# A change to a kernel

A Trainium2 kernel in raw Bass. Each change is traced through the code before it is run; then its result is given, and at the end why.

## The inputs

The reference program's inputs, by name, type and shape:

~~~text
x: float32 [4, 512, 256]
ctx_1024: float32 [4, 512, 256]
L0_xattn_Wq: float32 [256, 256]
L0_xattn_bq: float32 [256]
L0_xattn_Wk: float32 [256, 256]
L0_xattn_bk: float32 [256]
L0_xattn_Wv: float32 [256, 256]
L0_xattn_bv: float32 [256]
L0_xattn_Wo: float32 [256, 256]
L0_xattn_bo: float32 [256]
L0_ffn_w1: float32 [1024, 256]
L0_ffn_b1: float32 [1024]
L0_ffn_w2: float32 [256, 1024]
L0_ffn_b2: float32 [256]
~~~

## The kernel

This version passes the check below. Parts that the changes do not touch are left out, as marked.

~~~python
from contextlib import ExitStack
import numpy as np
import concourse.bass as bass
import concourse.mybir as mybir
F32 = mybir.dt.float32
BF16 = mybir.dt.bfloat16
I16 = mybir.dt.int16
I32 = mybir.dt.int32
ALU = mybir.AluOpType
ACT = mybir.ActivationFunctionType
AX = mybir.AxisListType
P = 128
NB, L, D = 4, 512, 256
H, DK = 16, 16
FF = 1024
NA = L // P
NC = D // P
NK = FF // P
TOPK = 6
NG = 2
GR = NB // NG * H
RE_E, IM_E, RE_O, IM_O = range(4)
NPART = 6
EPS = 1e-5
ABSENT = -3.0e38
SLOT = {0: 0, 3: 1, 2: 2, 1: 3}
# ... lines 27 to 32 left out
    def cos(f, n):
        return np.cos(theta * (np.multiply.outer(f, n) % L))
    def sin(f, n):
        return np.sin(theta * (np.multiply.outer(f, n) % L))
# ... lines 37 to 44 left out
    def im_even(n):
        rows = -c_even * sin(even, n)
        rows[0] = np.cos(np.pi * n) / L
        return rows
# ... lines 49 to 57 left out
def build(nc, x, ctx, wq_t, wkv_t, wo_t, bq, bkv, bo, w1_t, b1, w2_t, b2, c_forward, c_corr, c_out, c_eye, c_parts, out):
    es = ExitStack()
    with es:
        def sb(name, shape, dt=F32):
            return es.enter_context(nc.sbuf_tensor(name, shape, dt))
        def sem(name):
            return es.enter_context(nc.semaphore(name))
# ... lines 65 to 172 left out
        psum = es.enter_context(nc.psum_tensor("psum", [P, 8, L], F32))
        def bank(i):
            return psum[:, i, :]
        K_BANKS, Q_BANKS, A_BANKS = 0, 4, 6
        I_BANKS, O_BANKS, X_BANKS = 6, 2, 4
        M_BANKS = (A_BANKS, 0)
        H_BANKS, Y_BANKS, T_BANKS = 0, 4, 6
        def tile(m, j, back):
            return m - (back - j + NA - 1) // NA, (j - back) % NA, m * NA + (j - back)
        def t_bank(i):
            return bank(T_BANKS + i).bitcast(BF16)
        def x_bank(i):
            return bank(X_BANKS + i).bitcast(BF16)
        def rows(g):
            return slice(g * GR, (g + 1) * GR)
        s = {}
        for name in ("c_fwd_in", "wq_in", "wkv_in", "bias_in", "late_in", "b1_in", "b1_step", "b1_made", "s_full_made", "s_hi_made", "s_part_made", "s_mid_made", "aug_made", "w1_in", "w2_in", "x_in0", "x_in1", "x_in2", "x_in3", "c_in0", "c_in1", "c_in2", "c_in3",
# ... lines 190 to 197 left out
                     "stats2_made", "mv2_made", "xc_made", "xmax_made", "xv_made", "xve_made", "xr_made", "xraw_made", "xm_made", "xinv_made", "xscale_made", "xround", "xq_made", "b2_added",
                     "xt_done", "xt_copied", "h_done", "hid_made", "hss_made", "hmax_made", "hms_made", "hr_made", "hr127_made", "hm_made", "hinv_made", "hdeq_made",
                     "hscale_made", "hround", "hq_made", "ht_done", "ht_copied", "y_done", "y_made",
                     "stored"):
            s[name] = sem(name)
# ... lines 203 to 205 left out
        def by_heads(ap):
            return ap.rearrange("p f (h d) -> p f h d", d=DK)
        block = es.enter_context(nc.Block())
        @block.sync
        def _(sp):
# ... lines 211 to 231 left out
            for n in (2, 3):
                sp.wait_ge(s["cs_made"], n - 1)
                sp.dma_start(ctx_in[:, n % 2], ctx_v[:, n]).then_inc(s[f"c_in{n}"], 16)
            with sp.Fori(0, NB) as m:
                for j in range(NA):
                    sp.wait_ge(s["y_made"], m * NA + (j + 1))
                    sp.dma_start(out_v[:, m, j], res[:, m, j]).then_inc(s["stored"], 16)
            sp.wait_ge(s["stored"], 16 * NA * NB)
        LATE = 5 * 16
        @block.tensor
        def _(pe):
            def spectrum(dst, even, odd, c, done):
                cols = slice(c * P, (c + 1) * P)
                parts = dst.rearrange("q (k f) -> q k f", k=4)
                pe.matmul(parts[:, 0:2, 0:64], even[:, 0, cols], forward[:, 0:128].rearrange("p (k f) -> p k f", k=2),
                          start=True, stop=False)
                pe.matmul(parts[:, 0:2, 64:128], even[:, 1, cols], forward[:, 128:256].rearrange("p (k f) -> p k f", k=2),
                          start=False, stop=False)
                pe.matmul(dst[:, 256:512], odd[:, 0, cols], forward[:, 256:512], start=False, stop=False)
                pe.matmul(dst[:, 256:512], odd[:, 1, cols], forward[:, 512:768], start=False, stop=True).then_inc(done, 1)
            pe.wait_ge(s["c_fwd_in"], 16)
            def transform(n, between=None):
# ... lines 254 to 273 left out
            def kv_spectra(n, fam):
                if fam == 0:
                    pe.wait_ge(s["wkv_in"], 16)
                    pe.wait_ge(s["spec_copied"], n * 4 + 2)
                for part in range(2):
                    ft = 2 * fam + part
                    if n:
                        pe.wait_ge(s["kv_copied"], n * 4 - 3 + ft)
                    for c in range(NC):
                        mm = pe.matmul(bank(K_BANKS + ft), c_f[:, c, ft * P:(ft + 1) * P], wkv[:, c, :],
                                       start=(c == 0), stop=(c == NC - 1))
                    mm.then_inc(s["kv_done"], 1)
            def q_spectra(n, fam):
                if fam == 0:
                    pe.wait_ge(s["wq_in"], 16)
                    pe.wait_ge(s["spec_copied"], n * 4 + 4)
                if n:
                    pe.wait_ge(s["prod_used"], n * 2 - 1 + fam)
                for part in range(2):
                    ft = 2 * fam + part
                    for c in range(NC):
                        mm = pe.matmul(psum[:, Q_BANKS + fam, part * D:(part + 1) * D], x_f[:, c, ft * P:(ft + 1) * P],
                                       wq[:, c, :], start=(c == 0), stop=(c == NC - 1))
                mm.then_inc(s["q_done"], 1)
            def correlate(g):
                pe.wait_ge(s["cross_made"], g * 4 + 4)
                pe.wait_ge(s["late_in"], LATE)
                if g:
                    pe.wait_ge(s["kv_copied"], 4 * NB)
                for ft in range(4):
                    mm = pe.matmul(psum[0:GR, M_BANKS[g], :], cross[:, ft, rows(g)], to_corr[:, ft, :], start=(ft == 0), stop=(ft == 3))
                mm.then_inc(s["corr_done"], 1)
            def turn_g(g):
                pe.wait_ge(s["g_made"], g + 1)
                for a in range(NA):
                    mm = pe.transpose(psum[:, M_BANKS[g] + 1, a * GR:(a + 1) * GR], chosen[:, a * P:(a + 1) * P], eye[0:GR, 0:GR])
                mm.then_inc(s["g_t_done"], 1)
            def spectrum_g(g):
                pe.wait_ge(s["gs_made"], g * 2 + 2)
                gf = psum[:, M_BANKS[g], 0:4 * GR].rearrange("p (k n) -> p k n", k=4)
                r = rows(g)
                for part in range(2):
                    pe.matmul(gf[0:64, part, :], forward[:, part * 64:(part + 1) * 64], g_even[:, 0, r], start=True, stop=True)
                    pe.matmul(gf[64:128, part, :], forward[:, 128 + part * 64:128 + (part + 1) * 64], g_even[:, 1, r], start=True, stop=True)
                for part in range(2):
                    pe.matmul(gf[:, 2 + part, :], forward[:, 256 + part * P:256 + (part + 1) * P], g_odd[:, 0, r], start=True, stop=False)
                    mm = pe.matmul(gf[:, 2 + part, :], forward[:, 512 + part * P:512 + (part + 1) * P], g_odd[:, 1, r], start=False, stop=True)
                mm.then_inc(s["g_f_done"], 1)
            transform(0)
            transform(1)
            transform(2, between=lambda: correlate(0))
            turn_g(0)
            transform(3, between=lambda: spectrum_g(0))
            def inverse(n, c):
                if c == 0:
                    pe.wait_ge(s["out_re_made"], n + 1)
                    pe.wait_ge(s["out_im_made"], n + 1)
                if n:
                    pe.wait_ge(s["at_used"], n * 4 + (c - 3))
                else:
                    pe.wait_ge(s["g_f_copied"], 2)
                for ft in range(4):
                    fam, part = divmod(ft, 2)
                    mm = pe.matmul(psum[:, I_BANKS + c, fam * D:(fam + 1) * D], out_f[:, fam, part, c * P:(c + 1) * P],
                                   to_out[:, ft, :], start=(ft == 0), stop=(ft == 3))
                mm.then_inc(s["at_done"], 1)
            def project(n, half):
                if half == 0:
                    pe.wait_ge(s["at_used"], n * 4 + 2)
                for k in range(2):
                    a = 2 * half + k
                    for c in range(NC):
                        mm = pe.matmul(psum[:, O_BANKS + half, k * D:(k + 1) * D], out_t[:, c, SLOT[a], :], wo[:, c, :],
                                       start=(c == 0), stop=(c == NC - 1))
                mm.then_inc(s["at_done"], 1)
            def turn_x(n):
                pe.wait_ge(s["aug_made"], n + 1)
                pe.wait_ge(s["xq_made"], n + 1)
                if n:
                    pe.wait_ge(s["xt_copied"], n * 2)
                t = x_bank(0).rearrange("p (a c r) -> p a c r", a=NA, c=NC)
                for a in range(NA):
                    for c in range(NC):
                        pe.transpose(t[:, a, c, :], xq[:, a, c * P:(c + 1) * P], eye16[:])
                for a in range(NA):
                    mm = pe.transpose(x_bank(1)[0:NPART, a * P:(a + 1) * P], aug[:, a, :], eye16[:])
                mm.then_inc(s["xt_done"], 1)
            inverse(0, 0)
            inverse(0, 1)
            correlate(1)
            project(0, 0)
            project(0, 1)
            inverse(1, 0)
            inverse(1, 1)
            turn_g(1)
            spectrum_g(1)
            project(1, 0)
            project(1, 1)
            pe.wait_ge(s["consts"], 3)
            for n in (2, 3):
                inverse(n, 0)
                inverse(n, 1)
                turn_x(n - 2)
                project(n, 0)
                project(n, 1)
            def up(m, j, first=False):
                _, _, t = tile(m, j, 0)
                if j == 0:
                    pe.wait_ge(s["xt_copied"], m * 2 + 2)
                if not first or j >= 2:
                    pe.wait_ge(s["hid_made"], t - 1)
                for half in range(2):
                    cols = slice(half * L, (half + 1) * L)
                    dst = bank(H_BANKS + 2 * (j % 2) + half)
                    for c in range(NC):
                        pe.matmul(dst, xq_t[:, m, j, c, :], w1q[:, c, cols], start=(c == 0), stop=False)
                    mm = pe.matmul(dst, aug_t[:, m, j, :], b1_rows[:, cols], start=False, stop=True)
                mm.then_inc(s["h_done"], 1)
            def turn_h(m, j, first=False):
                m, j, t = tile(m, j, 2)
                pe.wait_ge(s["hq_made"], t + 1)
                if not first or j >= 2:
                    pe.wait_ge(s["ht_copied"], t - 1)
                for k in range(NK):
                    mm = pe.transpose(t_bank(j % 2)[:, k * P:(k + 1) * P], hq[:, j % 2, k * P:(k + 1) * P], eye16[:])
                mm.then_inc(s["ht_done"], 1)
            def down(m, j):
                m, j, t = tile(m, j, 3)
                pe.wait_ge(s["ht_copied"], t + 1)
                for k in range(NK):
                    mm = pe.matmul(psum[:, Y_BANKS + j % 2, 0:D], hq_t[:, j % 2, k, :], w2q[:, k, :],
                                   start=(k == 0), stop=(k == NK - 1))
                mm.then_inc(s["y_done"], 1)
            pe.wait_ge(s["w_quantised"], 2)
            pe.wait_ge(s["b1_made"], 1)
            pe.wait_ge(s["at_used"], 4 * NB)
            up(0, 0, True)
            up(0, 1, True)
            turn_x(2)
            up(0, 2, True)
            turn_h(0, 2, True)
            up(0, 3, True)
            pe.wait_ge(s["xt_copied"], 2 * NB - 2)
            down(0, 3)
            turn_h(0, 3, True)
            pe.wait_ge(s["y_made"], 1)
            turn_x(3)
            with pe.Fori(1, NB) as m:
                for j in range(NA):
                    up(m, j)
                    if j == 0:
                        pe.wait_ge(s["xt_copied"], 2 * NB)
                    down(m, j)
                    turn_h(m, j)
            down(NB, 0)
            turn_h(NB, 0)
            down(NB, 1)
            turn_h(NB, 1)
            down(NB, 2)
        @block.scalar
        def _(act):
            def copy_spectra(n, k):
                for c in range(NC):
                    act.wait_ge(s["spec_done"], n * 4 + (2 * k + c + 1))
                    act.copy((c_f, x_f)[k][:, c, :], bank(A_BANKS + c)).then_inc(s["spec_copied"], 1)
            def copy_kv(n, ft):
                act.wait_ge(s["kv_done"], n * 4 + (ft + 1))
                act.copy(kv_f[:, n, ft, :], bank(K_BANKS + ft)).then_inc(s["kv_copied"], 1)
            def exponents(g):
                act.wait_ge(s["neg_made"], g + 1)
                act.wait_ge(s["corr_copied"], g + 1)
                act.activation(expd[:], corr[:, 0:L], ACT.Exp, bias=neg_top[:, 0:1]).then_inc(s["exp_made"], 1)
            def copy_g(g):
                act.wait_ge(s["g_t_done"], g + 1)
                act.copy(g_t[:, :, rows(g)], psum[:, M_BANKS[g] + 1, 0:NA * GR].rearrange("p (a n) -> p a n", a=NA)).then_inc(s["g_t_copied"], 1)
            act.wait_ge(s["consts"], 1)
            act.activation(warm[:], half_neg[:, 0:1], ACT.Exp)
            for n in range(NB):
                copy_spectra(n, 0)
                if n:
                    copy_spectra(n, 1)
                for ft in range(4):
                    copy_kv(n, ft)
                if n == 0:
                    copy_spectra(n, 1)
                if n == 2:
                    exponents(0)
                    copy_g(0)
            def inverse_copy(n, c):
                act.wait_ge(s["at_done"], n * 4 + (c + 1))
                act.copy(pm[:, c], psum[:, I_BANKS + c, 0:2 * P]).then_inc(s["pm_copied"], 1)
            def centre(n):
                act.wait_ge(s["mv2_made"], n + 1)
                if n:
                    act.wait_ge(s["xround"], n)
                for a in range(NA):
                    ins = act.activation(xc[:, a, :], res[:, n, a, :], ACT.Identity, bias=mv[:, a, 0:1], scale=-1.0)
                ins.then_inc(s["xc_made"], 1)
            def copy_x(n):
                act.wait_ge(s["xt_done"], n + 1)
                act.copy(aug_t[:, n].rearrange("k a r -> k (a r)").bitcast(I32), x_bank(1)[0:NPART, 0:NA * P].bitcast(I32)).then_inc(s["xt_copied"], 1)
                act.copy(xq_t[:, n].rearrange("p a c r -> p (a c r)").bitcast(I32), x_bank(0).bitcast(I32)).then_inc(s["xt_copied"], 1)
            inverse_copy(0, 0)
            inverse_copy(0, 1)
            exponents(1)
            act.activation(warm[:], half_neg[:, 0:1], ACT.Gelu)
            inverse_copy(1, 0)
            inverse_copy(1, 1)
            copy_g(1)
            centre(0)
            for n in (2, 3):
                inverse_copy(n, 0)
                inverse_copy(n, 1)
                centre(n - 1)
                copy_x(n - 2)
            def gelu(m, j, first=False):
                _, _, t = tile(m, j, 0)
                act.wait_ge(s["h_done"], t + 1)
                if not first:
                    act.wait_ge(s["hq_made"], t - 3)
                hb = psum[:, H_BANKS + 2 * (j % 2):H_BANKS + 2 * (j % 2) + 2, :].rearrange("p k n -> p (k n)")
                act.activation(hid[j], hb, ACT.Gelu, scale=xdeq[:, m, j:j + 1]).then_inc(s["hid_made"], 1)
                act.wait_ge(s["hid_made"], t + 1)
                act.activation(hsquare, hid[j], ACT.Square, scale=FF ** -0.5, accum_out=hss[:, j:j + 1]).then_inc(s["hss_made"], 1)
            def copy_h(m, j, first=False):
                m, j, t = tile(m, j, 2)
                act.wait_ge(s["ht_done"], t + 1)
                if not first:
                    act.wait_ge(s["y_done"], t - 1)
                act.copy(hq_t[:, j % 2].rearrange("p k r -> p (k r)").bitcast(I32), t_bank(j % 2).bitcast(I32)).then_inc(s["ht_copied"], 1)
            gelu(0, 0, True)
            gelu(0, 1, True)
            copy_x(2)
            gelu(0, 2, True)
            copy_h(0, 2, True)
            gelu(0, 3, True)
            copy_h(0, 3, True)
            copy_x(3)
            with act.Fori(1, NB) as m:
                for j in range(NA):
                    gelu(m, j)
                    copy_h(m, j)
            copy_h(NB, 0)
            copy_h(NB, 1)
        @block.vector
        def _(dve):
            def normalise(n):
                for a in range(NA):
                    ins = dve.bn_stats(stats[:, a, :], res[:, n, a, :])
                ins.then_inc(s["stats_made"], 1)
                dve.wait_ge(s["stats_made"], n + 1)
                for a in range(NA):
                    ins = dve.bn_aggr(mv[:, a, :], stats[:, a, :])
                ins.then_inc(s["mv_made"], 1)
                dve.wait_ge(s["rstd_made"], n + 1)
                for a in range(NA):
                    ins = dve.tensor_scalar(xn[:, a, :], res[:, n, a, :], mv[:, a, 0:1], rstd[:, a:a + 1], ALU.subtract, ALU.mult)
                ins.then_inc(s["xn_made"], 1)
            def combine_x(n):
                dve.wait_ge(s["xn_made"], n + 1)
                dve.tensor_tensor(x_sum[:], xn[:, 0:2, :], xn[:, 2:4, :], ALU.add).then_inc(s["x_sum_made"], 1)
                if n:
                    dve.wait_ge(s["spec_done"], n * 4)
                dve.tensor_tensor(x_odd[:], xn[:, 0:2, :], xn[:, 2:4, :], ALU.subtract)
                dve.wait_ge(s["x_sum_made"], n + 1)
                dve.tensor_tensor(x_even[:, 0, :], x_sum[:, 0, :], x_sum[:, 1, :], ALU.add)
                dve.tensor_tensor(x_even[:, 1, :], x_sum[:, 0, :], x_sum[:, 1, :], ALU.subtract).then_inc(s["xs_made"], 1)
            def multiply(n):
                for fam in range(2):
                    q = psum[:, Q_BANKS + fam, :].rearrange("p (k d) -> p k d", k=2)
                    k_re, k_im = kv_f[:, n, 2 * fam, 0:D], kv_f[:, n, 2 * fam + 1, 0:D]
                    dve.wait_ge(s["q_done"], n * 2 + (fam + 1))
                    if fam == 0:
                        dve.scalar_tensor_tensor(q[0:1, 0, :], bq_row[:], float(L), q[0:1, 0, :], ALU.mult, ALU.add).then_inc(s["q_biased"], 1)
                        dve.wait_ge(s["kv_biased"], n + 1)
                        dve.wait_ge(s["q_biased"], n + 1)
                    dve.wait_ge(s["kv_copied"], n * 4 + (2 * fam + 2))
                    dve.tensor_tensor(prod[:, 0:2, :], q, kv_f[:, n, 2 * fam:2 * fam + 2, 0:D], ALU.mult)
                    dve.tensor_tensor(prod[:, 2, :], q[:, 1, :], k_re, ALU.mult)
                    dve.tensor_tensor(prod[:, 3, :], q[:, 0, :], k_im, ALU.mult).then_inc(s["prod_made"], 1)
                    dve.wait_ge(s["prod_made"], n * 2 + (fam + 1))
                    dve.tensor_reduce(prod_sum[:, fam, :, bass.ds(n * H, H)], prod[:].rearrange("p k (h d) -> p k h d", d=DK),
                                      AX.X, ALU.add).then_inc(s["prod_used"], 1)
                    dve.wait_ge(s["prod_used"], n * 2 + (fam + 1))
            dve.memset(half_neg[:], -0.5)
            dve.memset(eps[:], EPS)
            dve.memset(eps1[:], 1.0 + EPS)
            dve.memset(eps2[:], EPS * EPS)
            dve.memset(c127[:], 127.0)
            dve.memset(ones[:], 1.0)
            dve.memset(one_neg[:], -1.0).then_inc(s["consts"], 1)
            dve.memset(corr[:, L:L + 2], ABSENT).then_inc(s["consts"], 1)
            def sum_weights():
                for k, (w, arrived) in enumerate(((w1f, s["w1_in"]), (w2f, s["w2_in"]))):
                    dve.wait_ge(arrived, 16)
                    dve.tensor_reduce(wsum[:, k:k + 1], w[:], AX.X, ALU.add, apply_absolute_value=True).then_inc(s["wabs_made"], 1)
            def quantise_weights():
                dve.wait_ge(s["wtot_made"], 1)
                dve.tensor_scalar(wmean[:], wtot[:], 1.0 / (D * FF), 1e-5, ALU.mult, ALU.max).then_inc(s["wmean_made"], 1)
                dve.wait_ge(s["wmean_made"], 1)
                dve.tensor_scalar(wdeq[:], wmean[:], 1.0 / 127.0, None, ALU.mult).then_inc(s["wdeq_made"], 1)
                dve.wait_ge(s["wdeq_made"], 1)
                dve.reciprocal(winv[:], wdeq[:, 0:1])
                dve.reciprocal(wscale[:], wmean[:]).then_inc(s["wscale_made"], 1)
                dve.wait_ge(s["wscale_made"], 1)
                for k, (w, wq_) in enumerate(((w1f, w1q), (w2f, w2q))):
                    dve.tensor_scalar(wround, w[:], wscale[:, k:k + 1], 1.0, ALU.mult, ALU.min).then_inc(s["w_step"], 1)
                    dve.wait_ge(s["w_step"], k + 1)
                    dve.tensor_scalar(wq_[:].rearrange("p c n -> p (c n)"), wround, -1.0, None, ALU.max).then_inc(s["w_quantised"], 1)
                    dve.wait_ge(s["w_quantised"], k + 1)
            def part_b1():
                dve.wait_ge(s["b1_in"], 32)
                dve.tensor_copy(b1_part[:], b1_all[:]).then_inc(s["b1_step"], 1)
                dve.wait_ge(s["b1_step"], 1)
                dve.scalar_tensor_tensor(b1_all[:], b1_part[:], parts[:, 0:1], b1_all[:], ALU.mult, ALU.add).then_inc(s["b1_step"], 1)
                dve.wait_ge(s["b1_step"], 2)
                dve.tensor_copy(b1_part[:], b1_all[:]).then_inc(s["b1_step"], 1)
                dve.wait_ge(s["b1_step"], 3)
                dve.scalar_tensor_tensor(b1_rows[:], b1_part[:], parts[:, 1:2], b1_all[:], ALU.mult, ALU.add).then_inc(s["b1_made"], 1)
            def cross_spectra(g):
                r = rows(g)
                e_re, e_im = cross[:, RE_E:RE_O + 1:2, r], cross[:, IM_E:IM_O + 1:2, r]
                dve.tensor_tensor(e_re, prod_sum[:, :, 0, r], prod_sum[:, :, 1, r], ALU.add).then_inc(s["cross_made"], 1)
                dve.tensor_tensor(e_im, prod_sum[:, :, 2, r], prod_sum[:, :, 3, r], ALU.subtract).then_inc(s["cross_made"], 1)
                dve.wait_ge(s["cross_made"], g * 4 + 2)
                dve.tensor_copy(cross[0:1, RE_E, r], prod_sum[0:1, 0, 0, r]).then_inc(s["cross_made"], 1)
                dve.tensor_copy(cross[0:1, IM_E, r], prod_sum[0:1, 0, 1, r]).then_inc(s["cross_made"], 1)
            def choose(g):
                dve.wait_ge(s["corr_done"], g + 1)
                dve.tensor_copy(corr[:, 0:L], psum[0:GR, M_BANKS[g], :]).then_inc(s["corr_copied"], 1)
                dve.wait_ge(s["corr_copied"], g + 1)
                dve.max(top[:], corr[:, 0:L]).then_inc(s["max_made"], 1)
                dve.wait_ge(s["max_made"], g + 1)
                dve.tensor_scalar(neg_top[:], top[:, 0:1], -1.0, None, ALU.mult).then_inc(s["neg_made"], 1)
                dve.memset(top[:, TOPK:8], ABSENT).then_inc(s["sent_made"], 1)
                dve.wait_ge(s["sent_made"], g + 1)
                dve.match_replace(rest[:], top[:], corr[:], -1.0e38).then_inc(s["rest_made"], 1)
                dve.wait_ge(s["rest_made"], g + 1)
                dve.tensor_tensor(rest[:, 0:L], corr[:, 0:L], rest[:, 0:L], ALU.not_equal).then_inc(s["mask_made"], 1)
            def weigh(g):
                dve.wait_ge(s["mask_made"], g + 1)
                dve.wait_ge(s["exp_made"], g + 1)
                dve.tensor_tensor_reduce(out=expd[:], in0=expd[:], in1=rest[:, 0:L], scale=1.0, scalar=0.0,
                                         op0=ALU.mult, op1=ALU.add, accum_out=gsum[:]).then_inc(s["gsum_made"], 1)
                dve.wait_ge(s["gsum_made"], g + 1)
                dve.reciprocal(grec[:], gsum[:]).then_inc(s["grec_made"], 1)
                dve.wait_ge(s["grec_made"], g + 1)
                dve.tensor_scalar(chosen[:], expd[:], grec[:, 0:1], None, ALU.mult).then_inc(s["g_made"], 1)
            def combine_g(g):
                r = rows(g)
                dve.wait_ge(s["g_t_copied"], g + 1)
                dve.tensor_tensor(g_sum[:, :, r], g_t[:, 0:2, r], g_t[:, 2:4, r], ALU.add).then_inc(s["g_sum_made"], 1)
                dve.tensor_tensor(g_odd[:, :, r], g_t[:, 0:2, r], g_t[:, 2:4, r], ALU.subtract).then_inc(s["gs_made"], 1)
                dve.wait_ge(s["g_sum_made"], g + 1)
                dve.tensor_tensor(g_even[:, 0, r], g_sum[:, 0, r], g_sum[:, 1, r], ALU.add)
                dve.tensor_tensor(g_even[:, 1, r], g_sum[:, 0, r], g_sum[:, 1, r], ALU.subtract).then_inc(s["gs_made"], 1)
            def copy_g_spectrum(g):
                r = rows(g)
                dve.wait_ge(s["g_f_done"], g + 1)
                gf = psum[:, M_BANKS[g], 0:4 * GR].rearrange("p (f k n) -> p f k n", f=2, k=2)
                dve.tensor_copy(g_re[:, :, r], gf[:, :, 0, :]).then_inc(s["g_f_copied"], 1)
                dve.tensor_copy(g_im[:, :, r], gf[:, :, 1, :]).then_inc(s["g_f_copied"], 1)
                dve.wait_ge(s["g_f_copied"], g * 2 + 2)
                dve.tensor_copy(g_rx[:, :, r], g_re[:, :, r]).then_inc(s["g_ready"], 1)
                dve.wait_ge(s["g_ready"], g * 3 + 1)
                dve.tensor_copy(g_rx[0:1, 0, r], g_im[0:1, 0, r]).then_inc(s["g_ready"], 1)
                dve.wait_ge(s["g_ready"], g * 3 + 2)
                dve.memset(g_im[0:1, 0, r], 0.0).then_inc(s["g_ready"], 1)
            def g_of(g, n):
                return g[:, :, bass.ds(n * H, H)].unsqueeze(3).broadcast_to([P, 2, H, DK])
            def v_of(n, part):
                return by_heads(kv_f[:, n, part:part + 3:2, D:2 * D])
            def out_re_products(n):
                if n % (NB // NG) == 0:
                    dve.wait_ge(s["g_ready"], n // (NB // NG) * 3 + 3)
                if n:
                    dve.wait_ge(s["out_re_made"], n)
                dve.tensor_tensor(by_heads(m_a[:]), v_of(n, 0), g_of(g_re, n), ALU.mult)
                dve.tensor_tensor(by_heads(m_b[:]), v_of(n, 1), g_of(g_im, n), ALU.mult).then_inc(s["m_ab"], 1)
            def out_re(n):
                dve.wait_ge(s["m_ab"], n + 1)
                if n:
                    dve.wait_ge(s["at_done"], n * 4 - 2)
                dve.tensor_tensor(out_f[:, :, 0, :], m_a[:], m_b[:], ALU.subtract).then_inc(s["out_re_made"], 1)
            def inverse_out(n, c):
                dve.wait_ge(s["pm_copied"], n * 2 + (c + 1))
                odd = psum[:, I_BANKS + c, 2 * P:4 * P]
                dve.tensor_tensor(out_t[:, c, 0:2].rearrange("p a t -> p (a t)"), pm[:, c], odd, ALU.add)
                dve.tensor_tensor(out_t[:, c, 2:4].rearrange("p a t -> p (a t)"), pm[:, c], odd, ALU.subtract).then_inc(s["at_used"], 1)
            def add_residual(n, half):
                dve.wait_ge(s["at_done"], n * 4 + (3 + half))
                if half == 0:
                    dve.wait_ge(s["res_made"], n + 1)
                x1 = res[:, n, 2 * half:2 * half + 2, :].rearrange("p a d -> p (a d)")
                dve.tensor_tensor(x1, x1, bank(O_BANKS + half), ALU.add).then_inc(s["at_used"], 1)
            def stats2(n):
                dve.wait_ge(s["at_used"], n * 4 + 4)
                for a in range(NA):
                    ins = dve.bn_stats(stats[:, a, :], res[:, n, a, :])
                ins.then_inc(s["stats2_made"], 1)
            def mean_var2(n):
                dve.wait_ge(s["stats2_made"], n + 1)
                if n:
                    dve.wait_ge(s["xv_made"], n)
                for a in range(NA):
                    ins = dve.bn_aggr(mv[:, a, :], stats[:, a, :])
                ins.then_inc(s["mv2_made"], 1)
            def row_max(n):
                dve.wait_ge(s["xc_made"], n + 1)
                dve.tensor_reduce(xmax[:], xc[:], AX.X, ALU.max, apply_absolute_value=True).then_inc(s["xmax_made"], 1)
            def x_raw(n):
                dve.wait_ge(s["xmax_made"], n + 1)
                dve.wait_ge(s["xr_made"], n + 1)
                dve.tensor_tensor(xraw[:], xmax[:], xr[:], ALU.mult).then_inc(s["xraw_made"], 1)
            def x_clip(n):
                dve.wait_ge(s["xraw_made"], n + 1)
                dve.tensor_scalar(xm[:], xraw[:], 1e-5, None, ALU.max).then_inc(s["xm_made"], 1)
            def x_inverse(n):
                dve.wait_ge(s["xm_made"], n + 1)
                if n:
                    dve.wait_ge(s["s_full_made"], n)
                dve.reciprocal(xinv[:], xm[:]).then_inc(s["xinv_made"], 1)
                dve.tensor_scalar(xdeq[:, n], xm[:], wdeq[:, 0:1], None, ALU.mult)
            def x_scale(n):
                dve.wait_ge(s["xinv_made"], n + 1)
                dve.scalar_tensor_tensor(xscale[:], xinv[:], -127.0, xr[:], ALU.mult, ALU.mult).then_inc(s["xscale_made"], 1)
            def quantise_x(n):
                dve.wait_ge(s["xscale_made"], n + 1)
                if n:
                    dve.wait_ge(s["xq_made"], n)
                for a in range(NA):
                    ins = dve.tensor_scalar(xround[:, a, :], xc[:, a, :], xscale[:, a:a + 1], None, ALU.mult)
                ins.then_inc(s["xround"], 1)
                dve.wait_ge(s["xround"], n + 1)
                if n:
                    dve.wait_ge(s["xt_done"], n)
                dve.tensor_copy(xq[:].rearrange("p a d -> p (a d)"), xround[:].rearrange("p a d -> p (a d)")).then_inc(s["xq_made"], 1)
            def residual(n):
                if n:
                    x_raw(n - 1)
                add_residual(n, 0)
                if n:
                    x_clip(n - 1)
                add_residual(n, 1)
                if n:
                    x_inverse(n - 1)
                stats2(n)
                if n:
                    x_scale(n - 1)
            dve.wait_ge(s["c_in0"], 16)
            dve.tensor_tensor(c_sum[:], ctx_in[:, 0, 0:2, :], ctx_in[:, 0, 2:4, :], ALU.add).then_inc(s["c_sum_made"], 1)
            dve.tensor_tensor(c_odd[:], ctx_in[:, 0, 0:2, :], ctx_in[:, 0, 2:4, :], ALU.subtract)
            dve.wait_ge(s["c_sum_made"], 1)
            dve.tensor_tensor(c_even[:, 0, :], c_sum[:, 0, :], c_sum[:, 1, :], ALU.add)
            dve.tensor_tensor(c_even[:, 1, :], c_sum[:, 0, :], c_sum[:, 1, :], ALU.subtract).then_inc(s["cs_made"], 1)
            dve.wait_ge(s["x_in0"], 16)
            normalise(0)
            combine_x(0)
            dve.wait_ge(s["bias_in"], 48)
            dve.tensor_scalar(bkv_dc[:], bkv_row[:], float(L), None, ALU.mult).then_inc(s["bkv_made"], 1)
            dve.wait_ge(s["x_in1"], 16)
            normalise(1)
            combine_x(1)
            sum_weights()
            multiply(0)
            dve.wait_ge(s["x_in2"], 16)
            normalise(2)
            combine_x(2)
            quantise_weights()
            multiply(1)
            cross_spectra(0)
            dve.wait_ge(s["x_in3"], 16)
            normalise(3)
            choose(0)
            weigh(0)
            combine_x(3)
            dve.wait_ge(s["late_in"], LATE)
            dve.tensor_copy(eye16[:], eye[:]).then_inc(s["consts"], 1)
            multiply(2)
            combine_g(0)
            part_b1()
            copy_g_spectrum(0)
            out_re_products(0)
            out_re(0)
            multiply(3)
            cross_spectra(1)
            inverse_out(0, 0)
            inverse_out(0, 1)
            out_re_products(1)
            out_re(1)
            choose(1)
            weigh(1)
            residual(0)
            mean_var2(0)
            combine_g(1)
            inverse_out(1, 0)
            inverse_out(1, 1)
            copy_g_spectrum(1)
            out_re_products(2)
            out_re(2)
            row_max(0)
            residual(1)
            quantise_x(0)
            mean_var2(1)
            for n in (2, 3):
                inverse_out(n, 0)
                inverse_out(n, 1)
                if n + 1 < NB:
                    out_re_products(n + 1)
                row_max(n - 1)
                if n + 1 < NB:
                    out_re(n + 1)
                residual(n)
                quantise_x(n - 1)
                mean_var2(n)
            def hidden_max(m, j):
                _, _, t = tile(m, j, 0)
                dve.wait_ge(s["hid_made"], t + 1)
                dve.tensor_reduce(hmax[:, j:j + 1], hid[j], AX.X, ALU.max, apply_absolute_value=True).then_inc(s["hmax_made"], 1)
            def quantise_h(m, j, first=False):
                m, j, t = tile(m, j, 1)
                dve.wait_ge(s["hscale_made"], t + 1)
                dve.tensor_scalar(hround[:, j % 2, :], hid[j], hscale[:, j:j + 1], None, ALU.mult).then_inc(s["hround"], 1)
                dve.wait_ge(s["hround"], t + 1)
                if not first or j >= 2:
                    dve.wait_ge(s["ht_done"], t - 1)
                dve.tensor_copy(hq[:, j % 2, :], hround[:, j % 2, :]).then_inc(s["hq_made"], 1)
            def finish(m, j):
                m, j, t = tile(m, j, 3)
                dve.wait_ge(s["y_done"], t + 1)
                dve.wait_ge(s["hdeq_made"], t + 1)
                dve.wait_ge(s["b2_added"], t + 1)
                dve.scalar_tensor_tensor(res[:, m, j, :], psum[:, Y_BANKS + j % 2, 0:D], hdeq[:, j:j + 1],
                                         res[:, m, j, :], ALU.mult, ALU.add).then_inc(s["y_made"], 1)
            hidden_max(0, 0)
            dve.wait_ge(s["mv2_made"], NB)
            for a in range(NA):
                ins = dve.tensor_scalar(xc[:, a, :], res[:, NB - 1, a, :], mv[:, a, 0:1], -1.0, ALU.subtract, ALU.mult)
            ins.then_inc(s["xc_made"], 1)
            hidden_max(0, 1)
            quantise_h(0, 1, True)
            row_max(NB - 1)
            x_raw(NB - 1)
            hidden_max(0, 2)
            x_clip(NB - 1)
            quantise_h(0, 2, True)
            x_inverse(NB - 1)
            finish(0, 3)
            x_scale(NB - 1)
            hidden_max(0, 3)
            quantise_x(NB - 1)
            quantise_h(0, 3, True)
            with dve.Fori(1, NB) as m:
                for j in range(NA):
                    finish(m, j)
                    hidden_max(m, j)
                    quantise_h(m, j)
            finish(NB, 0)
            quantise_h(NB, 0)
            finish(NB, 1)
            finish(NB, 2)
        @block.gpsimd
        def _(pool):
            def layer_rstd(n):
                pool.wait_ge(s["mv_made"], n + 1)
                pool.tensor_scalar(var_all[:], mv[:, :, 1], 1.0, EPS, ALU.mult, ALU.add).then_inc(s["rstd_t"], 1)
                pool.wait_ge(s["rstd_t"], n + 1)
                pool.tensor_tensor(rstd[:], var_all[:], half_neg[:], ALU.pow).then_inc(s["rstd_made"], 1)
            def combine(n, p):
                pool.tensor_tensor(c_sum[:], ctx_in[:, p, 0:2, :], ctx_in[:, p, 2:4, :], ALU.add).then_inc(s["c_sum_made"], 1)
                if n:
                    pool.wait_ge(s["spec_done"], n * 4 - 2)
                pool.tensor_tensor(c_odd[:], ctx_in[:, p, 0:2, :], ctx_in[:, p, 2:4, :], ALU.subtract)
                pool.wait_ge(s["c_sum_made"], n + 1)
                pool.tensor_tensor(c_even[:, 0, :], c_sum[:, 0, :], c_sum[:, 1, :], ALU.add)
                pool.tensor_tensor(c_even[:, 1, :], c_sum[:, 0, :], c_sum[:, 1, :], ALU.subtract).then_inc(s["cs_made"], 1)
            def bias_kv(n):
                pool.wait_ge(s["kv_copied"], n * 4 + 1)
                row = kv_f[0:1, n, RE_E, :]
                pool.tensor_tensor(row, row, bkv_dc[:], ALU.add).then_inc(s["kv_biased"], 1)
            def bias_res(n):
                pool.wait_ge(s["xn_made"], n + 1)
                pool.tensor_tensor(res[:, n], res[:, n], bo_all[:].unsqueeze(1).broadcast_to([P, NA, D]), ALU.add).then_inc(s["res_made"], 1)
            pool.wait_ge(s["consts"], 1)
            layer_rstd(0)
            for n in range(NB):
                if n + 1 < NB:
                    layer_rstd(n + 1)
                if n == 0:
                    pool.wait_ge(s["bkv_made"], 1)
                bias_kv(n)
                if n + 1 < NB:
                    pool.wait_ge(s[f"c_in{n + 1}"], 16)
                    combine(n + 1, (n + 1) % 2)
                if n == 0:
                    pool.wait_ge(s["wabs_made"], 2)
                    pool.partition_all_reduce(wtot[:], wsum[:], P, bass.bass_isa.ReduceOp.add).then_inc(s["wtot_made"], 1)
                bias_res(n)
            def g_of(g, n):
                return g[:, :, bass.ds(n * H, H)].unsqueeze(3).broadcast_to([P, 2, H, DK])
            def v_of(n, part):
                return by_heads(kv_f[:, n, part:part + 3:2, D:2 * D])
            def out_im_products(n):
                if n % (NB // NG) == 0:
                    pool.wait_ge(s["g_ready"], n // (NB // NG) * 3 + 3)
                if n:
                    pool.wait_ge(s["out_im_made"], n)
                pool.tensor_tensor(by_heads(m_c[:]), v_of(n, 1), g_of(g_rx, n), ALU.mult)
                pool.tensor_tensor(by_heads(m_d[:]), v_of(n, 0), g_of(g_im, n), ALU.mult).then_inc(s["m_cd"], 1)
            def out_im(n):
                pool.wait_ge(s["m_cd"], n + 1)
                if n:
                    pool.wait_ge(s["at_done"], n * 4 - 2)
                pool.tensor_tensor(out_f[:, :, 1, :], m_c[:], m_d[:], ALU.add).then_inc(s["out_im_made"], 1)
            def h_math(m, j, first=False):
                p = slice(j, j + 1)
                _, _, t = tile(m, j, 0)
                pool.wait_ge(s["hss_made"], t + 1)
                pool.tensor_tensor(hms[:, p], hss[:, p], eps[:, 0:1], ALU.add).then_inc(s["hms_made"], 1)
                pool.wait_ge(s["hms_made"], t + 1)
                pool.tensor_tensor(hr[:, p], hms[:, p], half_neg[:, 0:1], ALU.pow).then_inc(s["hr_made"], 1)
                pool.wait_ge(s["hmax_made"], t + 1)
                pool.wait_ge(s["hr_made"], t + 1)
                pool.tensor_tensor(hr127[:, p], hr[:, p], c127[:, 0:1], ALU.mult).then_inc(s["hr127_made"], 1)
                pool.tensor_scalar(hm[:, p], hmax[:, p], hr[:, p], 1e-5, ALU.mult, ALU.max).then_inc(s["hm_made"], 1)
                pool.wait_ge(s["hm_made"], t + 1)
                pool.tensor_tensor(hinv[:, p], hm[:, p], one_neg[:, 0:1], ALU.pow).then_inc(s["hinv_made"], 1)
                pool.wait_ge(s["hr127_made"], t + 1)
                pool.wait_ge(s["hinv_made"], t + 1)
                pool.tensor_tensor(hscale[:, p], hinv[:, p], hr127[:, p], ALU.mult).then_inc(s["hscale_made"], 1)
                if not first:
                    pool.wait_ge(s["y_made"], t - 3)
                pool.tensor_tensor(hdeq[:, p], hm[:, p], wdeq[:, 1:2], ALU.mult).then_inc(s["hdeq_made"], 1)
            def x_rms(n):
                pool.wait_ge(s["mv2_made"], n + 1)
                pool.tensor_tensor(xv[:], mv[:, :, 1], eps1[:], ALU.mult).then_inc(s["xv_made"], 1)
                pool.wait_ge(s["xv_made"], n + 1)
                pool.tensor_tensor(xve[:], xv[:], eps2[:], ALU.add).then_inc(s["xve_made"], 1)
                pool.wait_ge(s["xve_made"], n + 1)
                if n:
                    pool.wait_ge(s["xscale_made"], n)
                pool.tensor_tensor(xr[:], xve[:], half_neg[:], ALU.pow).then_inc(s["xr_made"], 1)
            def aug_parts(n):
                pool.wait_ge(s["xinv_made"], n + 1)
                pool.tensor_tensor(s_full[:], xinv[:], winv[:].broadcast_to([P, NA]), ALU.mult).then_inc(s["s_full_made"], 1)
                if n:
                    pool.wait_ge(s["xt_done"], n)
                pool.wait_ge(s["s_full_made"], n + 1)
                pool.tensor_tensor(aug[:, :, 0:3], s_full[:].unsqueeze(2).broadcast_to([P, NA, 3]), ones[:], ALU.mult).then_inc(s["s_hi_made"], 1)
                pool.wait_ge(s["s_hi_made"], n + 1)
                pool.tensor_tensor(s_part[:], s_full[:], aug[:, :, 0], ALU.subtract).then_inc(s["s_part_made"], 1)
                pool.wait_ge(s["s_part_made"], n + 1)
                pool.tensor_tensor(aug[:, :, 3:5], s_part[:].unsqueeze(2).broadcast_to([P, NA, 2]), ones[:, :, 0:2], ALU.mult).then_inc(s["s_mid_made"], 1)
                pool.wait_ge(s["s_mid_made"], n + 1)
                pool.tensor_tensor(aug[:, :, 5], s_part[:], aug[:, :, 3], ALU.subtract).then_inc(s["aug_made"], 1)
            def add_b2(m, j):
                if j == 0:
                    pool.wait_ge(s["xc_made"], m + 1)
                pool.tensor_tensor(res[:, m, j, :], res[:, m, j, :], b2_all[:], ALU.add).then_inc(s["b2_added"], 1)
            pool.wait_ge(s["late_in"], LATE)
            pool.wait_ge(s["w_quantised"], 2)
            for n in (0, 1):
                out_im_products(n)
                out_im(n)
            x_rms(0)
            out_im_products(2)
            out_im(2)
            aug_parts(0)
            out_im_products(3)
            x_rms(1)
            out_im(3)
            aug_parts(1)
            x_rms(2)
            aug_parts(2)
            x_rms(3)
            h_math(0, 0, True)
            add_b2(0, 0)
            h_math(0, 1, True)
            add_b2(0, 1)
            aug_parts(3)
            for j in range(2, NA):
                h_math(0, j, True)
                add_b2(0, j)
            with pool.Fori(1, NB) as m:
                for j in range(NA):
                    h_math(m, j)
                    add_b2(m, j)
def kernel(**inputs):
    import concourse.bacc as bacc
    from concourse.bass_utils import run_bass_kernel_spmd
    def given(name):
        return np.ascontiguousarray(inputs[name])
    def turned(name):
        return np.ascontiguousarray(np.asarray(inputs[name]).T)
    forward, to_corr, to_out, eye, parts = dft_constants()
    arrays = {
        "x": given("x"),
        "ctx": given("ctx_1024"),
        "wq_t": turned("L0_xattn_Wq"),
        "wkv_t": np.concatenate([turned("L0_xattn_Wk"), turned("L0_xattn_Wv")], axis=1),
        "wo_t": turned("L0_xattn_Wo"),
        "bq": given("L0_xattn_bq"),
        "bkv": np.concatenate([given("L0_xattn_bk"), given("L0_xattn_bv")]),
        "bo": given("L0_xattn_bo"),
        "w1_t": turned("L0_ffn_w1"),
        "b1": given("L0_ffn_b1"),
        "w2_t": turned("L0_ffn_w2"),
        "b2": given("L0_ffn_b2"),
        "c_forward": forward,
        "c_corr": to_corr,
        "c_out": to_out,
        "c_eye": eye,
        "c_parts": parts,
    }
    nc = bacc.Bacc("TRN2", target_bir_lowering=False, num_devices=1)
    args = [nc.dram_tensor(f"in_{k}", a.shape, mybir.dt.from_np(a.dtype), kind="ExternalInput").ap() for k, a in arrays.items()]
    out = nc.dram_tensor("out", (NB, L, D), F32, kind="ExternalOutput").ap()
    build(nc, *args, out)
    r = run_bass_kernel_spmd(nc, [{f"in_{k}": a for k, a in arrays.items()}], core_ids=[0])
    return r.results[0]["out"]
~~~

## The check

Each version is built for the chip and then run in the instruction-level simulator with its race detector on. The run must end, and the outputs must be finite and agree with the reference within bounds. A version can fail by a data race, a semaphore race, a deadlock, NaN or inf, wrong values, a read of memory that it has not written, or a refusal by the build. The simulator fills memory that was never written with NaN and refuses most reads of bytes that still belong to an earlier tile.

## Change 1, to the kernel above

~~~diff
--- before.py
+++ after.py
@@ -416,13 +416,17 @@
             pe.wait_ge(s["xt_copied"], 2 * NB - 2)
             down(0, 3)
             turn_h(0, 3, True)
-            pe.wait_ge(s["y_made"], 1)
-            turn_x(3)
-            with pe.Fori(1, NB) as m:
+            for j in range(NA):
+                up(1, j)
+                if j == 0:
+                    pe.wait_ge(s["y_made"], 1)
+                    turn_x(3)
+                    pe.wait_ge(s["xt_copied"], 2 * NB)
+                down(1, j)
+                turn_h(1, j)
+            with pe.Fori(2, NB) as m:
                 for j in range(NA):
                     up(m, j)
-                    if j == 0:
-                        pe.wait_ge(s["xt_copied"], 2 * NB)
                     down(m, j)
                     turn_h(m, j)
             down(NB, 0)
@@ -493,6 +497,8 @@
                     act.wait_ge(s["hq_made"], t - 3)
                 hb = psum[:, H_BANKS + 2 * (j % 2):H_BANKS + 2 * (j % 2) + 2, :].rearrange("p k n -> p (k n)")
                 act.activation(hid[j], hb, ACT.Gelu, scale=xdeq[:, m, j:j + 1]).then_inc(s["hid_made"], 1)
+            def square(m, j):
+                _, _, t = tile(m, j, 0)
                 act.wait_ge(s["hid_made"], t + 1)
                 act.activation(hsquare, hid[j], ACT.Square, scale=FF ** -0.5, accum_out=hss[:, j:j + 1]).then_inc(s["hss_made"], 1)
             def copy_h(m, j, first=False):
@@ -502,17 +508,25 @@
                     act.wait_ge(s["y_done"], t - 1)
                 act.copy(hq_t[:, j % 2].rearrange("p k r -> p (k r)").bitcast(I32), t_bank(j % 2).bitcast(I32)).then_inc(s["ht_copied"], 1)
             gelu(0, 0, True)
+            square(0, 0)
             gelu(0, 1, True)
+            square(0, 1)
             copy_x(2)
-            gelu(0, 2, True)
-            copy_h(0, 2, True)
-            gelu(0, 3, True)
-            copy_h(0, 3, True)
-            copy_x(3)
-            with act.Fori(1, NB) as m:
+            for j in (2, 3):
+                gelu(0, j, True)
+                copy_h(0, j, True)
+                square(0, j)
+            for j in range(NA):
+                gelu(1, j)
+                if j == 0:
+                    copy_x(3)
+                copy_h(1, j)
+                square(1, j)
+            with act.Fori(2, NB) as m:
                 for j in range(NA):
                     gelu(m, j)
                     copy_h(m, j)
+                    square(m, j)
             copy_h(NB, 0)
             copy_h(NB, 1)
         @block.vector
@@ -790,10 +804,12 @@
                 _, _, t = tile(m, j, 0)
                 dve.wait_ge(s["hid_made"], t + 1)
                 dve.tensor_reduce(hmax[:, j:j + 1], hid[j], AX.X, ALU.max, apply_absolute_value=True).then_inc(s["hmax_made"], 1)
-            def quantise_h(m, j, first=False):
+            def quantise_h(m, j):
                 m, j, t = tile(m, j, 1)
                 dve.wait_ge(s["hscale_made"], t + 1)
                 dve.tensor_scalar(hround[:, j % 2, :], hid[j], hscale[:, j:j + 1], None, ALU.mult).then_inc(s["hround"], 1)
+            def whole_h(m, j, first=False):
+                m, j, t = tile(m, j, 1)
                 dve.wait_ge(s["hround"], t + 1)
                 if not first or j >= 2:
                     dve.wait_ge(s["ht_done"], t - 1)
@@ -811,25 +827,30 @@
                 ins = dve.tensor_scalar(xc[:, a, :], res[:, NB - 1, a, :], mv[:, a, 0:1], -1.0, ALU.subtract, ALU.mult)
             ins.then_inc(s["xc_made"], 1)
             hidden_max(0, 1)
-            quantise_h(0, 1, True)
+            quantise_h(0, 1)
+            whole_h(0, 1, True)
             row_max(NB - 1)
             x_raw(NB - 1)
             hidden_max(0, 2)
             x_clip(NB - 1)
-            quantise_h(0, 2, True)
+            quantise_h(0, 2)
             x_inverse(NB - 1)
-            finish(0, 3)
+            whole_h(0, 2, True)
             x_scale(NB - 1)
             hidden_max(0, 3)
+            quantise_h(0, 3)
+            finish(0, 3)
+            whole_h(0, 3, True)
             quantise_x(NB - 1)
-            quantise_h(0, 3, True)
             with dve.Fori(1, NB) as m:
                 for j in range(NA):
-                    finish(m, j)
                     hidden_max(m, j)
                     quantise_h(m, j)
+                    finish(m, j)
+                    whole_h(m, j)
+            quantise_h(NB, 0)
             finish(NB, 0)
-            quantise_h(NB, 0)
+            whole_h(NB, 0)
             finish(NB, 1)
             finish(NB, 2)
         @block.gpsimd
@@ -945,8 +966,8 @@
             aug_parts(1)
             x_rms(2)
             aug_parts(2)
+            h_math(0, 0, True)
             x_rms(3)
-            h_math(0, 0, True)
             add_b2(0, 0)
             h_math(0, 1, True)
             add_b2(0, 1)
~~~

### Trace

1. Hunks in order.
   - PE: trip m=1 is peeled. `up(1,0)` now precedes `y_made>=1` and `turn_x(3)`. `xt_copied>=2*NB` sits before `down(1,0)`. The Fori starts at 2. Banks 0-7 are involved.
   - ACT: `square` is split from `gelu` (hid, hsquare, hss). It runs directly after gelu for tiles 0 and 1, and after `copy_h` from then on. Trip m=1 is peeled with `copy_x(3)` after `gelu(1,0)`.
   - DVE: `quantise_h` is split into a scale part (hround) and `whole_h` (hq). `finish` moves between them, in the prologue, loop and tail, and `quantise_x(3)` moves last before the loop.
   - Pool: `h_math(0,0)` moves ahead of `x_rms(3)`.

2. Indices. With T = 4m+j, `tile` gives t=T-1, T-2, T-3 for back 1, 2, 3. For example, `tile(1,0,3)` gives m=0, j=1, t=1, and `tile(4,0,1)` gives m=3, j=3, t=15. PE covers T=4..7 peeled and 8..15 in Fori(2,4), and ACT does the same. DVE and Pool keep Fori(1,4). Every stage reaches 16 tiles: ups 0-15; downs t=0, then 1..12, then 13, 14, 15. Counts agree.

3. Can `up(1,0)` run early? It waits for `xt_copied>=4`, which covers batch 1's xq_t and aug_t. It then waits for `hid_made>=3`, so gelu t=2 has left banks 0 and 1. It touches neither bank 4 nor bank 5. `xdeq[:,1]` was written before quantise_x(1), which precedes the xt_copied count that was awaited. Closed.

4. Banks 4 and 5, shared by X and Y. `down(0,3)` is t=0 in bank 4, behind `xt_copied>=6`. `y_made>=1` then puts `turn_x(3)` after the read by finish t=0. Bank 5 was last read by copy_x(2), covered by `xt_copied>=6`. `down(1,0)` is t=1 in bank 5, and the peeled `xt_copied>=8` puts it after both copies of copy_x(3). Closed for this trip.

5. Does moving `finish` expose a Y bank? `down` waits only for `ht_copied>=t+1`, while its bank was read by finish t-2. The chain is ht_copied t+1, from turn_h t, from `hq_made>=t+1`, from whole_h t. In DVE iteration T=t+1 the order is hidden_max(T), quantise_h(T-1), finish(T-3=t-2), whole_h(t). The hq increment therefore still follows that finish in the strict FIFO. First case: t=2, where prologue `finish(0,3)` (t=0) precedes `whole_h(0,3,True)` (t=2). Next: t=3, finish t=1 inside `finish(1,0)`. Last: t=15, where `finish(NB,0)` (t=13) precedes `whole_h(NB,0)`. All three hold.

6. hround slots. quantise_h t writes slot t%2, last read by whole_h t-2. Between them whole_h t-1 waits for `hround>=t`, an increment from an instruction issued after whole_h t-2, so that earlier read has completed. For t=2, `whole_h(0,2)` waits for hround>=2. The write-then-read of the same tile has `hround>=t+1` inside whole_h. The hq write keeps `ht_done>=t-1`; at t=2 that is 1, and `j >= 2` makes the wait present despite first=True. Closed.

7. hid and hss on ACT. Square t waits for `hid_made>=t+1`, so the gelu result has landed. gelu t overwrites hid[j] of t-4 after `hq_made>=t-3`. That implies hround and hscale for t-4, hence Pool's hss read and DVE's max read; square t-4 lies before hscale t-4 through hss_made. The hss column rewrite is covered by the same chain. Successive writes to hsquare have a hid_made wait between them, whose increment was issued after the earlier square. The hsquare allocation is left out, but its first writer stays square t=0.

8. copy_h before square: can it cycle? In ACT iteration T, copy_h t=T-2 needs turn_h T-2, which needs hq_made>=T-1, produced in DVE iteration T-1. That needs hidden_max(T-1), given by gelu T-1, and hscale for T-2, given by square T-2, both in earlier ACT iterations. It also needs finish(T-4), whose down ran in PE iteration T-1. None needs square T. DVE iteration T then needs gelu T, square T-1 and down(T-3). `down(T-3)` needs copy_h T-3 from ACT iteration T-1. No cycle.

9. Start-up by hand.
   - DVE: hidden_max 0, xc, hidden_max 1, quantise t=0 needing hscale_made>=1. Pool's `h_math(0,0)` needs hss_made>=1 and hmax_made>=1; both exist before any wait on batch 3's statistics.
   - Then x_raw(3) needs xr_made>=4. Pool runs x_rms(3) next, needing mv2_made>=4 and xscale_made>=3, which DVE has already issued.
   - quantise t=1 needs hscale 2 from h_math(0,1), after add_b2(0,0) with xc_made>=1. Available.
   - hidden_max 3 needs gelu(0,3), behind copy_h t=0 and square t=2. turn_h t=0 needs hq_made>=1. Available.
   - quantise t=2 needs h_math(0,2), which follows aug_parts(3), needing xinv_made>=4. `x_inverse(NB - 1)` was issued earlier. Also xt_done>=3 comes from turn_x(2). Available.
   - finish t=0 needs y_done>=1, hdeq_made>=1 and b2_added>=1, all met. whole_h t=2 and quantise_x(3) follow.

10. The peeled trip. PE: up t=4, y_made>=1, turn_x(3) with aug_made>=4 and xq_made>=4, neither depending on gelu(1,0). ACT: gelu t=4 needs h_done>=5 and hq_made>=1, then copy_x(3) needs xt_done>=4. PE then sees xt_copied=8, down t=1, turn_h t=2 with hq_made>=3. copy_h t=2 needs ht_done>=3 and y_done>=1. DVE: hidden_max 4, quantise t=3 with hscale 4, finish t=1 with y_done>=2, whole_h t=3 with ht_done>=2. It proceeds.

11. Pool's later waits. h_math T emits hscale before `y_made>=T-3`. At T=4 that is 1, already done; at T=15 it is 12, finish t=11, which needs y_done 12, hdeq 12 and b2_added 12. hdeq cannot block the quantise of its own tile. hscale[:,j] is rewritten after hmax_made>=T+1, which DVE issues after quantise t=T-4. Closed.

12. x_rms(3) delayed: does anything overwrite mv, xv or xve first? mean_var2(3) is the last mv writer, and xv and xve are Pool's own. The xr write keeps `xscale_made>=3`, and x_raw(3) reads only after xr_made>=4. Closed.

13. xq and tail. quantise_x(3) waits for xt_done>=3 before rewriting xq. Tail: quantise t=15, finish 13, whole_h 15 (ht_done>=14), matching PE down 13, turn_h 14, down 14, turn_h 15, down 15. ACT's copy_h 14 and 15 follow the loop. Each moved semaphore retains one incrementing engine in issue order. Operands are unchanged, so legality stays.

14. Weighing. No fault was found. The riskiest access is `down` overwriting a Y bank without its own y_made wait; finish issued before whole_h, reached through hq_made and ht_copied, closes it. Forecast: the version should pass. Residual doubt is in the buffer layout left out.

Verdict before the run: it passes the check (chance of passing: 91 in 100).

### Result

The version passed the check.

## Why change 1 passed

A near version deadlocked:

~~~text
DeadlockException: Deadlock detected!
simulate(): machine quiescent with 7 timeline(s) still parked — deadlock:
  Core 0: PE waits for ACT, ACT waits for PE.
  The program has branches, so an instruction said to be still to come may never run.
  Core 0: PE is stuck at I-587 (EventSemaphore, just before kernel.py:404): xt_copied (Sem193) is 6 and must be >= 8. ACT I-1079 (TensorCopy, kernel.py:478) would add 1, but comes 2 instructions after I-1076, where ACT is stuck; 1 more instruction would add to it.
[cut]
~~~

From that version to this one:

~~~diff
--- before.py
+++ after.py
@@ -519,7 +519,7 @@
             for j in range(NA):
                 gelu(1, j)
-                copy_h(1, j)
                 if j == 0:
                     copy_x(3)
+                copy_h(1, j)
                 square(1, j)
             with act.Fori(2, NB) as m:
~~~

The easiest place to break is the peeled trip m=1. PE now runs `up(1, j)`, then `turn_x(3)`, then `pe.wait_ge(s["xt_copied"], 2 * NB)`, and only then `down(1, j)` and `turn_h(1, j)`. For j=0 that `turn_h` is tile 2, and it raises `ht_done` to 3. ACT's `copy_h(1, 0)` is also tile 2 and waits for `ht_done` >= 3. The two increments that lift `xt_copied` from 6 to 8 both come from `copy_x(3)`. The `if j == 0: copy_x(3)` placed ahead of `copy_h(1, j)` lets PE pass its wait. `copy_x(3)` itself needs only `xt_done` >= 4, which `turn_x(3)` gives before PE waits.

The near version has `copy_h(1, j)` first. Its message shows PE parked with `xt_copied` at 6 and needing 8. ACT is stuck at I-1076, two instructions before I-1079, which would add 1, and one more instruction would add to it. That fits `copy_x(3)` queued behind the copy. ACT's own wait is not printed; likely it is `ht_done` >= 3. The rule is in-order issue on each engine's stream plus these waits; it comes from the code, and the message confirms the cycle.

On a chip. No chip run of this version is shown, and a pass in the simulator leaves that open.

The trace in hindsight. The forecast was right. Step 10 decided it: it put `copy_x(3)` after `gelu(1, 0)`, let PE see 8, and only then ran `turn_h` and `copy_h` of tile 2. It did not say that the reverse order closes a cycle, and step 14 named the Y banks as riskiest instead.

Step 9 is false where it says both increments exist "before any wait on batch 3's statistics": `mean_var2(3)` waits for `stats2_made` >= 4 ahead of `hidden_max(0, 0)`, which gives `hmax_made` 1. This is harmless, since that wait needs nothing from `x_rms(3)`.

The other counts recount correctly. Step 7 leaned on the `hsquare` allocation, which is left out; the pass settles that doubt for the checker only.

To carry over. When a loop trip is peeled and a one-off copy moves into it, list for each engine what stands ahead of that copy, and check that none of it waits for work the partner engine issues only after waiting for the copy.
